# A change to a kernel

A Trainium2 kernel in raw Bass. Each change is traced through the code before it is run; then its result is given, and at the end why.

## The inputs

From the reference program:

~~~python
kernel_name = 'mk_rec_standalone_d1_rec_r8_9e02f9'
_drawn_inputs = setup_inputs
def setup_inputs(seed: int=0):
    np.random.seed(seed)
    _w = jnp.asarray
    def _rec_inputs():
        import jax
        import jax.numpy as jnp
        _rk = jax.random.key(seed)
        r_input_data = jax.random.uniform(jax.random.fold_in(_rk, 1), (512, 12500), jnp.float32, 0.0, 1)
        return r_input_data
    r_input_data = _rec_inputs()
    def _L0_rec_setup():
        import jax, jax.numpy as jnp
        import numpy as np
        B, N_DIMS, EMBED_DIM = (1024, 12500, 16)
        H1, H2 = (128, 64)
        def _xavier(key, shape):
            fan_in, fan_out = (shape[-1], shape[-2] if len(shape) > 1 else shape[-1])
            lim = jnp.sqrt(6.0 / (fan_in + fan_out)).astype(jnp.float32)
            return jax.random.uniform(key, shape, jnp.float32, -lim, lim)
        key = jax.random.key(seed)
        ks = jax.random.split(key, 9)
        input_data = jax.random.uniform(ks[0], (B, N_DIMS), jnp.float32)
        W_lin = _xavier(ks[1], (1, N_DIMS))
        b_lin = jnp.zeros((1,), jnp.float32)
        factors = _xavier(ks[2], (N_DIMS, EMBED_DIM))
        W1 = _xavier(ks[3], (H1, EMBED_DIM))
        b1 = jnp.zeros((H1,), jnp.float32)
        W2 = _xavier(ks[4], (H2, H1))
        b2 = jnp.zeros((H2,), jnp.float32)
        W3 = _xavier(ks[5], (1, H2))
        b3 = jnp.zeros((1,), jnp.float32)
        return {'input_data': input_data, 'W_lin': W_lin, 'b_lin': b_lin, 'factors': factors, 'W1': W1, 'b1': b1, 'W2': W2, 'b2': b2, 'W3': W3, 'b3': b3}
    _L0_rec_all = _L0_rec_setup()
    _L0_rec_in = {k: v for k, v in _L0_rec_all.items() if k in ('W_lin', 'b_lin', 'factors', 'W1', 'b1', 'W2', 'b2', 'W3', 'b3')}
    del _L0_rec_all
    return {'r_input_data': r_input_data, 'L0_rec_W_lin': _L0_rec_in['W_lin'], 'L0_rec_b_lin': _L0_rec_in['b_lin'], 'L0_rec_factors': _L0_rec_in['factors'], 'L0_rec_W1': _L0_rec_in['W1'], 'L0_rec_b1': _L0_rec_in['b1'], 'L0_rec_W2': _L0_rec_in['W2'], 'L0_rec_b2': _L0_rec_in['b2'], 'L0_rec_W3': _L0_rec_in['W3'], 'L0_rec_b3': _L0_rec_in['b3']}
def setup_inputs(seed=0):
    import zlib
    import numpy as np
    out = dict(_drawn_inputs(seed))
    spreads = {'L0_rec_b1': (0.0, 0.8), 'L0_rec_b2': (0.0, 2.0)}
    factors = {'L0_rec_W2': 4.205,
     'r_input_data': 3.761,
     'L0_rec_W_lin': 8.0,
     'L0_rec_factors': 4.932,
     'L0_rec_W1': 7.117}
    for name, (base, spread) in spreads.items():
        noise = np.random.default_rng([zlib.crc32(name.encode()), seed]).standard_normal(out[name].shape)
        drawn = base * np.exp(spread * noise) if base else spread * noise
        out[name] = jnp.asarray(drawn.astype(out[name].dtype))
    for name, factor in factors.items():
        out[name] = (out[name] * factor).astype(out[name].dtype)
    return out
~~~

## The kernel

This version passes the check below.

~~~python
from contextlib import ExitStack
import concourse.bass as bass
from concourse import mybir
F32 = mybir.dt.float32
BF16 = mybir.dt.bfloat16
ALU = mybir.AluOpType
ACT = mybir.ActivationFunctionType
AX_X = mybir.AxisListType.X
P = 128
B = 512
D = 12500
E = 16
H1, H2 = 128, 64
QUAD = 32
TILES = P // QUAD
BLOCK = B // TILES
HALF = B // 2
CHUNKS = -(-D // P)
LAST_ROWS = D - (CHUNKS - 1) * P
W = E + 1
ROWS = W + 1
GROUP = TILES
XW = GROUP * B
ROW = XW + GROUP * W
RING = 4
LAPS = 6
GROUPS = LAPS * RING
assert GROUPS * GROUP + 2 == CHUNKS
ENDS = (P, LAST_ROWS)
SQUARES = ((0, XW // 2), (XW // 2, XW))
EARLY = RING - 1
C_W1 = 0
C_W2 = C_W1 + H1
C_W3 = C_W2 + H2
C_B2 = C_W3 + 2
C_SUMS = C_B2 + 1
C_A = C_SUMS + 2
C_B = C_A + 1
C_PAIR = C_B + 1
C_END = C_PAIR + TILES
C_ALL = C_END + 2 * W
ONE_LIN, ONE = 30, 31
def build(nc, groups, end0, end1, params, out):
    with ExitStack() as ctx:
        def sb(name, shape, dt=F32):
            return ctx.enter_context(nc.sbuf_tensor(name, shape, dt))
        def psum(name, shape):
            return ctx.enter_context(nc.psum_tensor(name, shape, F32))
        def sem(name):
            return ctx.enter_context(nc.semaphore(name))
        xw = sb("xw", [P, RING, ROW])
        sq = sb("sq", [P, RING, XW])
        fsq = sb("fsq", [P, RING, GROUP * E])
        gz = sb("gz", [P, RING, GROUP * ROWS])
        xe = sb("xe", [P, 2, B])
        sqe = sb("sqe", [P, 2, B])
        fsqe = sb("fsqe", [P, 2, E])
        ge = sb("ge", [P, 2])
        par = sb("par", [P, C_ALL])
        pick = sb("pick", [QUAD, P], BF16)
        ones = sb("ones", [QUAD, B], BF16)
        zeros = sb("zeros", [QUAD, B], BF16)
        warm = sb("warm", [P, 1])
        emb_sb = sb("emb_sb", [P, B])
        h1_sb = sb("h1_sb", [P, B])
        h2_sb = sb("h2_sb", [P, HALF])
        line = sb("line", [P, BLOCK])
        s2 = sb("s2", [P, BLOCK])
        sig = sb("sig", [P, BLOCK])
        y = sb("y", [P, BLOCK])
        emb = psum("emb", [P, B])
        h2 = psum("h2", [P, B])
        h1 = [psum(f"h1_{q}", [P, B]) for q in range(TILES)]
        sums = psum("sums", [P, B])
        fin = psum("fin", [P, B])
        loaded = [sem(f"loaded{r}") for r in range(RING)]
        end_loaded = [sem(f"end_loaded{t}") for t in range(2)]
        par_loaded = sem("par_loaded")
        cleared = sem("cleared")
        inits_set = sem("inits_set")
        act_squared = sem("act_squared")
        dve_squared = sem("dve_squared")
        embedded = sem("embedded")
        squares_used = sem("squares_used")
        fsq_done = sem("fsq_done")
        g_done = sem("g_done")
        end_fsq = sem("end_fsq")
        end_g = sem("end_g")
        emb_copied = [sem(f"emb_copied{q}") for q in range(TILES)]
        h1_done = sem("h1_done")
        h1_relu = [sem(f"h1_relu{q}") for q in range(TILES)]
        h2_done = sem("h2_done")
        h2_relu = sem("h2_relu")
        sums_done = sem("sums_done")
        line_done = sem("line_done")
        s2_done = sem("s2_done")
        fin_done = sem("fin_done")
        sig_done = sem("sig_done")
        y_done = sem("y_done")
        stored = sem("stored")
        def factors(r):
            return xw[:, r, XW:ROW].rearrange("p (c k) -> p c k", k=W)[:, :, 0:E]
        def quarter(q):
            return slice(q * BLOCK, (q + 1) * BLOCK)
        def squares_weights(r, c):
            return gz[:, r, c * ROWS:(c + 1) * ROWS]
        h2_bank = (h2, emb)
        def pair(k):
            return slice(k * BLOCK, (k + 1) * BLOCK)
        b2 = par[:, C_B2:C_B2 + 1]
        block = ctx.enter_context(nc.Block())
        @block.sync
        def _(sp):
            for n in range(GROUPS):
                if n >= RING:
                    sp.wait_ge(embedded, n - RING + 1)
                    sp.wait_ge(act_squared, n - RING + 2)
                    sp.wait_ge(dve_squared, n - RING + 2)
                sp.dma_start(xw[:, n % RING, :], groups[n]).then_inc(loaded[n % RING], 16)
                if n == 0:
                    sp.dma_start(par[:, :], params).then_inc(par_loaded, 16)
            for t, end in enumerate((end0, end1)):
                sp.dma_start(xe[0:ENDS[t], t, :], end).then_inc(end_loaded[t], 16)
            sp.wait_ge(y_done, 1)
            sp.dma_start(out.rearrange("(q b) -> q b", b=BLOCK), y[::QUAD, :]).then_inc(stored, 16)
            sp.wait_ge(stored, 16)
        @block.gpsimd
        def _(pool):
            nc.gpsimd.memset(pick[:, :], 0.0).then_inc(cleared, 1)
            nc.gpsimd.memset(ones[:, :], 0.0).then_inc(cleared, 1)
            nc.gpsimd.memset(zeros[:, :], 0.0).then_inc(inits_set, 1)
            pool.wait_ge(cleared, 2)
            nc.gpsimd.memset(pick[0:1, ONE_LIN:ONE + 1], 1.0).then_inc(inits_set, 1)
            nc.gpsimd.memset(ones[0:1, :], 1.0).then_inc(inits_set, 1)
            nc.gpsimd.memset(sq[:, RING - 1, 0:XW // 2], 0.0).then_inc(act_squared, 1)
            nc.gpsimd.memset(sq[:, RING - 1, XW // 2:XW], 0.0).then_inc(dve_squared, 1)
            nc.gpsimd.memset(gz[:, :, :], 0.0).then_inc(squares_used, EARLY)
        @block.scalar
        def _(act):
            nc.scalar.activation(warm[:, :], nc.const_aps.tensor(0.0, (P, 1), F32), ACT.Sigmoid)
            a, b = SQUARES[0]
            with act.Fori(0, LAPS) as lap:
                for r in range(RING):
                    act.wait_ge(loaded[r], (lap + 1) * 16)
                    act.wait_ge(squares_used, lap * RING + r + 1)
                    nc.scalar.activation(sq[:, r, a:b], xw[:, r, a:b], ACT.Square).then_inc(act_squared, 1)
            for t, rows in enumerate(ENDS):
                act.wait_ge(end_loaded[t], 16)
                nc.scalar.activation(sqe[0:rows, t, 0:HALF], xe[0:rows, t, 0:HALF], ACT.Square).then_inc(act_squared, 1)
            act.wait_ge(embedded, GROUPS + 2)
            for q in range(TILES):
                nc.scalar.copy(emb_sb[:, quarter(q)], emb[:, quarter(q)]).then_inc(emb_copied[q], 1)
            for q in (2, 3):
                act.wait_ge(h1_done, q + 1)
                nc.scalar.activation(h1_sb[:, quarter(q)], h1[q][:, 0:BLOCK], ACT.Relu).then_inc(h1_relu[q], 1)
            act.wait_ge(par_loaded, 16)
            act.wait_ge(h2_done, 4)
            nc.scalar.activation(h2_sb[:, pair(1)], h2_bank[1][:, 0:BLOCK], ACT.Relu, bias=b2).then_inc(h2_relu, 1)
            act.wait_ge(fin_done, 1)
            nc.scalar.activation(sig[:, :], fin[:, 0:BLOCK], ACT.Sigmoid).then_inc(sig_done, 1)
        @block.vector
        def _(dve):
            def factor_squares(dst, f):
                return nc.vector.scalar_tensor_tensor(out=dst, in0=f, scalar=-0.5, in1=f, op0=ALU.mult, op1=ALU.mult)
            def square(dst, src):
                nc.vector.tensor_tensor(dst, src, src, ALU.mult).then_inc(dve_squared, 1)
            dve.wait_ge(par_loaded, 16)
            end_factors = par[:, C_END:C_ALL].rearrange("p (c k) -> p c k", k=W)[:, :, 0:E]
            factor_squares(fsqe[:, :, :], end_factors).then_inc(end_fsq, 1)
            dve.wait_ge(end_fsq, 1)
            nc.vector.tensor_reduce(ge[:, :], fsqe[:, :, :], AX_X, ALU.add).then_inc(end_g, 1)
            a, b = SQUARES[1]
            with dve.Fori(0, LAPS) as lap:
                for r in range(RING):
                    dve.wait_ge(loaded[r], (lap + 1) * 16)
                    dve.wait_ge(squares_used, lap * RING + r + 1)
                    slot = fsq[:, r, :].rearrange("p (c k) -> p c k", k=E)
                    factor_squares(slot, factors(r)).then_inc(fsq_done, 1)
                    square(sq[:, r, a:b], xw[:, r, a:b])
                    dve.wait_ge(fsq_done, lap * RING + r + 1)
                    sums_at = gz[:, r, :].rearrange("p (c k) -> p c k", k=ROWS)[:, :, W]
                    nc.vector.tensor_reduce(sums_at, slot, AX_X, ALU.add).then_inc(g_done, 1)
            for t, rows in enumerate(ENDS):
                dve.wait_ge(end_loaded[t], 16)
                square(sqe[0:rows, t, HALF:B], xe[0:rows, t, HALF:B])
            for q in (0, 1):
                dve.wait_ge(h1_done, q + 1)
                nc.vector.tensor_scalar(h1_sb[:, quarter(q)], h1[q][:, 0:BLOCK], 0.0, None, ALU.max).then_inc(h1_relu[q], 1)
            dve.wait_ge(sums_done, 1)
            nc.vector.tensor_scalar(line[:, :], sums[:, 0:BLOCK], par[:, C_A:C_A + 1], par[:, C_B:C_B + 1],
                                    ALU.mult, ALU.add).then_inc(line_done, 1)
            dve.wait_ge(line_done, 1)
            nc.vector.tensor_tensor(s2[:, :], sums[:, 0:BLOCK], line[:, :], ALU.mult).then_inc(s2_done, 1)
            dve.wait_ge(h2_done, 2)
            nc.vector.tensor_scalar(h2_sb[:, pair(0)], h2_bank[0][:, 0:BLOCK], b2, 0.0, ALU.add, ALU.max).then_inc(h2_relu, 1)
            dve.wait_ge(sig_done, 1)
            nc.vector.tensor_scalar(y[:, :], sig[:, :], 5.0, 0.5, ALU.mult, ALU.add).then_inc(y_done, 1)
        @block.tensor
        def _(pe):
            def add(acc, weights, data):
                return nc.tensor.matmul(acc, weights, data, start=False, stop=True, skip_group_check=True)
            pe.wait_ge(inits_set, 3)
            nc.tensor.matmul(emb[:, :], pick[:, :], ones[:, :], start=True, stop=True)
            for acc in (sums, fin):
                nc.tensor.matmul(acc[:, 0:BLOCK], zeros[:, 0:P], zeros[:, 0:BLOCK], start=True, stop=True)
            def emb_products(r):
                for c in range(GROUP):
                    last = add(emb[QUAD * c:QUAD * c + W, :], xw[:, r, XW + c * W:XW + (c + 1) * W],
                               xw[:, r, c * B:(c + 1) * B])
                return last
            def square_products(r):
                for c in range(GROUP):
                    last = add(emb[QUAD * c:QUAD * c + ROWS, :], squares_weights(r, c), sq[:, r, c * B:(c + 1) * B])
                return last
            pe.wait_ge(squares_used, EARLY)
            with pe.Fori(0, LAPS) as lap:
                for r in range(RING):
                    pe.wait_ge(act_squared, lap * RING + r + 1)
                    pe.wait_ge(dve_squared, lap * RING + r + 1)
                    pe.wait_ge(g_done, lap * RING + r)
                    square_products((r - 1) % RING).then_inc(squares_used, 1)
                    pe.wait_ge(loaded[r], (lap + 1) * 16)
                    emb_products(r).then_inc(embedded, 1)
            def column(c):
                return par[:, c:c + 1]
            def by_quarters(acc, width, weights, data, rows=P):
                for q in range(TILES):
                    last = add(acc[QUAD * q:QUAD * q + width, quarter(q)], weights[0:rows, :], data[0:rows, quarter(q)])
                return last
            def row_product(acc, weights, data, width=1):
                for q in range(TILES):
                    last = add(acc[QUAD * q:QUAD * q + width, 0:BLOCK], weights(q), data(q))
                return last
            def quarters(t):
                return lambda q: t[:, quarter(q)]
            pe.wait_ge(par_loaded, 16)
            for t, rows in enumerate(ENDS):
                pe.wait_ge(end_loaded[t], 16)
                by_quarters(emb, W, par[:, C_END + t * W:C_END + (t + 1) * W], xe[:, t, :], rows).then_inc(embedded, 1)
            def group_squares(c):
                row_product(fin, lambda q: squares_weights(RING - 1, c)[:, W:ROWS],
                            lambda q: sq[:, RING - 1, c * B + q * BLOCK:c * B + (q + 1) * BLOCK])
            def second_layer(q):
                pe.wait_ge(h1_relu[q], 1)
                rows = slice(q % 2 * H2, (q % 2 + 1) * H2)
                nc.tensor.matmul(h2_bank[q // 2][rows, 0:BLOCK], par[:, C_W2:C_W2 + H2], h1_sb[:, quarter(q)],
                                 start=True, stop=True).then_inc(h2_done, 1)
            pe.wait_ge(act_squared, GROUPS + 1)
            pe.wait_ge(dve_squared, GROUPS + 1)
            pe.wait_ge(g_done, GROUPS)
            group_squares(0)
            group_squares(1)
            for q in range(TILES):
                pe.wait_ge(emb_copied[q], 1)
                nc.tensor.matmul(h1[q][:, 0:BLOCK], par[:, C_W1:C_W1 + H1], emb_sb[:, quarter(q)],
                                 start=True, stop=True).then_inc(h1_done, 1)
            row_product(sums, lambda q: par[:, C_SUMS:C_SUMS + 2], quarters(emb_sb), 2).then_inc(sums_done, 1)
            group_squares(2)
            second_layer(0)
            second_layer(1)
            group_squares(3)
            second_layer(2)
            second_layer(3)
            pe.wait_ge(end_g, 1)
            for t, rows in enumerate(ENDS):
                pe.wait_ge(act_squared, GROUPS + t + 2)
                pe.wait_ge(dve_squared, GROUPS + t + 2)
                row_product(fin, lambda q: ge[0:rows, t:t + 1], lambda q: sqe[0:rows, t, quarter(q)])
            pe.wait_ge(s2_done, 1)
            row_product(fin, lambda q: par[:, C_PAIR + q:C_PAIR + q + 1], lambda q: s2[:, :])
            pe.wait_ge(h2_relu, 2)
            row_product(fin, lambda q: par[:, C_W3 + q % 2:C_W3 + q % 2 + 1],
                        lambda q: h2_sb[:, pair(q // 2)]).then_inc(fin_done, 1)
def kernel(r_input_data, L0_rec_W_lin, L0_rec_b_lin, L0_rec_factors, L0_rec_W1, L0_rec_b1,
           L0_rec_W2, L0_rec_b2, L0_rec_W3, L0_rec_b3):
    import numpy as np
    import concourse.bacc as bacc
    from concourse.bass_utils import run_bass_kernel_spmd
    xt = np.asarray(r_input_data).T
    weights = np.concatenate([np.asarray(L0_rec_factors), np.asarray(L0_rec_W_lin).T], axis=1)
    full = GROUPS * GROUP * P
    groups = np.concatenate([
        xt[:full].reshape(GROUPS, GROUP, P, B).transpose(0, 2, 1, 3).reshape(GROUPS, P, XW),
        weights[:full].reshape(GROUPS, GROUP, P, W).transpose(0, 2, 1, 3).reshape(GROUPS, P, GROUP * W)], axis=2)
    end0, end1 = np.ascontiguousarray(xt[full:full + P]), np.ascontiguousarray(xt[full + P:])
    params = np.zeros((P, C_ALL), np.float32)
    for q in range(0, P, QUAD):
        params[q:q + E, C_W1:C_W1 + H1] = np.asarray(L0_rec_W1).T
        params[q:q + E, C_SUMS] = 1
        params[q + E:q + ROWS, C_SUMS + 1] = 1
        params[q, C_A] = 0.5
        params[q + 1, C_B] = 1
        params[q:q + 2, C_PAIR + q // QUAD] = 1
    params[ONE, C_W1:C_W1 + H1] = np.asarray(L0_rec_b1)
    params[:, C_W2:C_W2 + H2] = np.asarray(L0_rec_W2).T
    for h in range(2):
        params[h * H2:(h + 1) * H2, C_W3 + h] = np.asarray(L0_rec_W3)[0]
        params[h * H2:(h + 1) * H2, C_B2] = np.asarray(L0_rec_b2)
    params[ONE_LIN, C_SUMS + 1] = np.asarray(L0_rec_b_lin)[0]
    params[ONE, C_SUMS + 1] = np.asarray(L0_rec_b3)[0]
    for t in range(2):
        end = weights[full + t * P:full + (t + 1) * P]
        params[:len(end), C_END + t * W:C_END + (t + 1) * W] = end
    nc = bacc.Bacc("TRN2", target_bir_lowering=False, num_devices=1)
    arrays = {"groups": groups, "end0": end0, "end1": end1, "params": params}
    args = [nc.dram_tensor(name, a.shape, F32, kind="ExternalInput").ap() for name, a in arrays.items()]
    args.append(nc.dram_tensor("out", (B,), F32, kind="ExternalOutput").ap())
    build(nc, *args)
    return run_bass_kernel_spmd(nc, [arrays], core_ids=[0]).results[0]["out"]
~~~

## The check

Each version is built for the chip and then run in the instruction-level simulator with its race detector on. The run must end, and the outputs must be finite and agree with the reference within bounds. A version can fail by a data race, a semaphore race, a deadlock, NaN or inf, wrong values, a read of memory that it has not written, or a refusal by the build. The simulator fills memory that was never written with NaN and refuses most reads of bytes that still belong to an earlier tile.

## Change 1, to the kernel above

~~~diff
--- before.py
+++ after.py
@@ -134,7 +134,8 @@
             nc.gpsimd.memset(ones[0:1, :], 1.0).then_inc(inits_set, 1)
             nc.gpsimd.memset(sq[:, RING - 1, 0:XW // 2], 0.0).then_inc(act_squared, 1)
             nc.gpsimd.memset(sq[:, RING - 1, XW // 2:XW], 0.0).then_inc(dve_squared, 1)
-            nc.gpsimd.memset(gz[:, :, :], 0.0).then_inc(squares_used, EARLY)
+            nc.gpsimd.memset(gz[:, 0:EARLY, :], 0.0).then_inc(squares_used, EARLY)
+            nc.gpsimd.memset(gz[:, EARLY, :], 0.0).then_inc(g_done, 1)
         @block.scalar
         def _(act):
             nc.scalar.activation(warm[:, :], nc.const_aps.tensor(0.0, (P, 1), F32), ACT.Sigmoid)
@@ -169,6 +170,7 @@
             factor_squares(fsqe[:, :, :], end_factors).then_inc(end_fsq, 1)
             dve.wait_ge(end_fsq, 1)
             nc.vector.tensor_reduce(ge[:, :], fsqe[:, :, :], AX_X, ALU.add).then_inc(end_g, 1)
+            dve.wait_ge(g_done, 1)
             a, b = SQUARES[1]
             with dve.Fori(0, LAPS) as lap:
                 for r in range(RING):
@@ -217,7 +219,7 @@
                 for r in range(RING):
                     pe.wait_ge(act_squared, lap * RING + r + 1)
                     pe.wait_ge(dve_squared, lap * RING + r + 1)
-                    pe.wait_ge(g_done, lap * RING + r)
+                    pe.wait_ge(g_done, lap * RING + r + 1)
                     square_products((r - 1) % RING).then_inc(squares_used, 1)
                     pe.wait_ge(loaded[r], (lap + 1) * 16)
                     emb_products(r).then_inc(embedded, 1)
@@ -247,7 +249,7 @@
                                  start=True, stop=True).then_inc(h2_done, 1)
             pe.wait_ge(act_squared, GROUPS + 1)
             pe.wait_ge(dve_squared, GROUPS + 1)
-            pe.wait_ge(g_done, GROUPS)
+            pe.wait_ge(g_done, GROUPS + 1)
             group_squares(0)
             group_squares(1)
             for q in range(TILES):
~~~

### Trace

1. The hunks, in order.
 - Pool: the one memset of `gz[:, :, :]` (+3 on `squares_used`) becomes a memset of `gz[:, 0:EARLY, :]` (slots 0–2, +3 on `squares_used`) and one of `gz[:, EARLY, :]` (slot 3, +1 on `g_done`).
 - Vector: `dve.wait_ge(g_done, 1)` comes in after the `ge` reduction, before the loop.
 - PE loop: the `g_done` wait goes from `lap * RING + r` to `lap * RING + r + 1`.
 - PE tail: the `g_done` wait goes from GROUPS (24) to 25.

2. Is every byte of `gz` still zeroed? `gz` holds RING = 4 slots of GROUP*ROWS = 4*18 = 72 floats. `0:EARLY` covers slots 0, 1, 2, and index EARLY = 3 covers the last. The two regions are disjoint and together are the whole buffer. Both are fp32 SBUF memsets on Pool, the same kind as before. The second pattern is [128, 72] with unit step, so it is a plain operand.

3. Who writes slots 0–2 next, and what orders that after their memset? Vector's `tensor_reduce(sums_at, ...)` in iteration r = 0, lap 0 follows `dve.wait_ge(squares_used, lap * RING + r + 1)`, here 1. PE increments `squares_used` only after its own `pe.wait_ge(squares_used, EARLY)`, so the first increment can only be the memset's 3. Slots 0, 1 and 2 are zeroed before any column W is written. PE's readers of those slots sit behind the same wait for 3.

4. Slot 3 no longer rides on `squares_used`. Can PE read it before its memset lands? The first PE trip, lap 0, r = 0, runs `square_products((0 - 1) % RING)`, which is slot 3. Before it stands `pe.wait_ge(g_done, 1)`. If Vector could supply that 1 by its group 0 reduction, the read would be unprotected. Vector now holds at `dve.wait_ge(g_done, 1)` before its loop, and every Vector increment of `g_done` is inside the loop. The first increment is therefore always Pool's, and the wait has one meaning.

5. Can Vector's write of slot 3 meet the memset? At r = 3 it waits for `squares_used` 4, that is PE's first trip, which itself followed Pool's `g_done`. Vector's own wait for 1 also orders it directly.

6. Counts in the loop. `g_done` is 1 + number of completed reductions.
 - Trip 1 (lap 0, r = 1): waits for 2, reduction of group 0, reads slot 0.
 - Trip 10 (lap 2, r = 2): waits for 11, reductions of groups 0–9, reads slot 1, which is group 9.
 - Trip 23 (lap 5, r = 3): waits for 24, reductions through group 22, reads slot 2, group 22.
 - Tail: waits for 25 = 1 + 24, all reductions, then `group_squares` reads slot 3, group 23.
 The total of increments is 25, so the last wait is met.

7. Does anything else count `g_done`? The sync queue waits on `embedded`, `act_squared` and `dve_squared` only; the ACT queue does not use it. Vector's `fsq_done` waits are untouched, and no other constant needs shifting.

8. Could a circle of waits arise? Pool waits only on `cleared`, which it increments itself, so both memsets complete. Vector's new wait depends on Pool alone; the instructions before it depend on `par_loaded` and `end_fsq`. PE trip 0 needs `act_squared` 1 and `dve_squared` 1 from Pool's `sq` memsets and `g_done` 1 from Pool. It then raises `squares_used` to 4, which frees Vector's and ACT's group 3. Trip 1 needs group 0's work, which of `squares_used` needed only 1. The chain unwinds.

9. Does splitting the Pool instruction disturb `act_squared` or `dve_squared`? Their Pool increments still come on the `sq` memsets, ahead of the `squares_used` memset on the same queue. The Trainium skill's GPSIMD page warns that Pool cores are not barriered between instructions, but the two new memsets touch disjoint bytes and neither reads. ACT and Vector still add to those two semaphores only after `squares_used` rises, so the earlier order is kept.

10. Weighing: the riskiest new access is PE's first read of slot 3, closed by `pe.wait_ge(g_done, lap * RING + r + 1)` together with Vector's `dve.wait_ge(g_done, 1)`, which keeps Pool's increment first. All shifted counts agree and the arithmetic is unchanged. The forecast is a pass.

Verdict before the run: it passes the check (chance of passing: 95 in 100).

### Result

The version passed the check. It also gave the right result on a Trainium2 chip.

## Why change 1 passed

A near version failed with a semaphore race:

~~~text
SemaphoreRace: DVE (I-232) increments semaphore 114:g_done from 1 to 2 and is not ordered after PE (I-294)'s wait for it >= 1, which can be met by Pool (I-153) (incremented it to 1) and also by this update: on hardware the wait may pass after either.
~~~

From that version to this one:

~~~diff
--- before.py
+++ after.py
@@ -171,4 +171,5 @@
             dve.wait_ge(end_fsq, 1)
             nc.vector.tensor_reduce(ge[:, :], fsqe[:, :, :], AX_X, ALU.add).then_inc(end_g, 1)
+            dve.wait_ge(g_done, 1)
             a, b = SQUARES[1]
             with dve.Fori(0, LAPS) as lap:
~~~

The place most easily broken is PE's first trip. It reads slot 3 of `gz` through `square_products((r - 1) % RING)`, and slot 3's memset no longer counts on `squares_used`; it counts on `g_done`, which Vector's reductions also increment. PE waits there with `pe.wait_ge(g_done, lap * RING + r + 1)`, a wait for 1. Vector's first reduction in the loop waits there only for `loaded[0]`, `squares_used` at 1 and its own `fsq_done`, so nothing in the loop makes it follow Pool's memset of slot 3 or PE's wait.

`dve.wait_ge(g_done, 1)` before the loop closes this. Every Vector increment of `g_done` lies behind it, so the first increment can only be Pool's, and a value of 1 means that slot 3 is zeroed.

The near version lacks exactly that line. Its message names the pair: Pool (I-153) brings `g_done` to 1, DVE (I-232) brings it from 1 to 2, and PE (I-294)'s wait for 1 can be met by either. The deciding rule, which the message applies: a wait for at least a count is refused when an increment that it did not count can also meet it in place of one that it counted, and is ordered neither after the wait nor after the increments that it counted. The consequence, PE reading slot 3 before its zeros land, follows from the code and was not run.

The trace in hindsight. The forecast was right. Step 4 decided it: it asked whether Vector's group 0 reduction could supply the 1 for PE's first wait, and closed that with `dve.wait_ge(g_done, 1)` ahead of every Vector increment. The near version's message confirms that this was the live risk. Recounted: 4*18 = 72 floats per slot; waits of 1, 2, 11 and 24 in trips 0, 1, 10 and 23; 24 reductions plus Pool's 1 give 25 for the tail wait. Step 7 is false in one word: the sync queue does not wait on those three semaphores "only", since it also waits on `y_done` and `stored`; neither is `g_done`, so its conclusion stands. No step rested on left-out lines or a guess. The result settles the doubt of step 8 about a circle of waits: the run ended, and the chip also gave the right result.

To carry over. When a second engine's increment is moved onto a semaphore that another engine already counts, and a wait is to be met by that increment alone, check that the old producer's first increment is ordered after the new increment or after the wait that counts it, so that the wait value has one meaning.
